# A change to a kernel

A Trainium2 kernel in Tile for eight cores. Each change is traced through the code before it is run; then its result is given, and at the end why.

## The reference

~~~python
import numpy as np
import jax
import jax.numpy as jnp
def _softmax(x, axis=-1):
    return jax.nn.softmax(x, axis=axis)
def _gelu(x):
    return jax.nn.gelu(x, approximate=True)
def _silu(x):
    return jax.nn.silu(x)
def _sigmoid(x):
    return jax.nn.sigmoid(x)
def _layernorm(x, axis=-1, eps=1e-05):
    m = jnp.mean(x, axis=axis, keepdims=True)
    v = jnp.var(x, axis=axis, keepdims=True)
    return (x - m) / jnp.sqrt(v + eps)
def _scatter_add(tgt, idx, src, axis=0):
    return tgt.at[idx].add(src)
def _segment_sum(src, seg, n):
    return jax.ops.segment_sum(src, seg, n)
kernel_name = 'mk_adaln_d1_jaxref_r4_f0587b'
def setup_float32(seed: int=0):
    np.random.seed(seed)
    _w = jnp.asarray
    def _L0_attn_setup():
        import jax, jax.numpy as jnp
        import numpy as np
        B, S, E, H, P = (2, 512, 256, 16, 512)
        HD = E // H
        key = jax.random.key(0)
        ks = jax.random.split(key, 10)
        std = E ** (-0.5)
        x = jax.random.normal(ks[0], (B, S, E), jnp.float32)
        Wq = jax.random.normal(ks[1], (E, E), jnp.float32) * std
        Wk = jax.random.normal(ks[2], (E, E), jnp.float32) * std
        Wv = jax.random.normal(ks[3], (E, E), jnp.float32) * std
        Wo = jax.random.normal(ks[4], (E, E), jnp.float32) * std
        rel_key = jax.random.normal(ks[5], (P, HD), jnp.float32) * 0.02
        z = jnp.zeros((E,), jnp.float32)
        return {'x': x, 'Wq': Wq, 'bq': z, 'Wk': Wk, 'bk': z, 'Wv': Wv, 'bv': z, 'Wo': Wo, 'bo': z, 'rel_key': rel_key}
    _L0_attn_in = _L0_attn_setup()
    def _L0_ffn_setup():
        import jax, jax.numpy as jnp
        import numpy as np
        B, S, D, O, E, K = (2, 512, 256, 256, 8, 2)
        key = jax.random.key(0)
        ks = jax.random.split(key, 6)
        def w(k, shape, fan_in):
            return jax.random.normal(k, shape, jnp.float32) * fan_in ** (-0.5)
        return {'x': jax.random.normal(ks[0], (B, S, D), jnp.float32), 'gate_w': w(ks[1], (E, D), D), 'gate_b': jnp.zeros((E,), jnp.float32), 'w1': w(ks[2], (E, D, O), D), 'b1': jnp.zeros((E, O), jnp.float32), 'w2': w(ks[3], (E, O, O), O), 'b2': jnp.zeros((E, O), jnp.float32), 'w3': w(ks[4], (E, O, O), O), 'b3': jnp.zeros((E, O), jnp.float32)}
    _L0_ffn_in = _L0_ffn_setup()
    _L0_c = _w((lambda *s: np.random.randn(*s).astype(np.float32) * 0.05)(4, 256))
    _L0_wmod = _w((lambda *s: np.random.randn(*s).astype(np.float32) * 0.05)(256, 6 * 256) * 256 ** (-0.5))
    _d = {'L0_attn_x': _L0_attn_in['x'], 'L0_attn_Wq': _L0_attn_in['Wq'], 'L0_attn_bq': _L0_attn_in['bq'], 'L0_attn_Wk': _L0_attn_in['Wk'], 'L0_attn_bk': _L0_attn_in['bk'], 'L0_attn_Wv': _L0_attn_in['Wv'], 'L0_attn_bv': _L0_attn_in['bv'], 'L0_attn_Wo': _L0_attn_in['Wo'], 'L0_attn_bo': _L0_attn_in['bo'], 'L0_attn_rel_key': _L0_attn_in['rel_key'], 'L0_ffn_gate_w': _L0_ffn_in['gate_w'], 'L0_ffn_gate_b': _L0_ffn_in['gate_b'], 'L0_ffn_w1': _L0_ffn_in['w1'], 'L0_ffn_b1': _L0_ffn_in['b1'], 'L0_ffn_w2': _L0_ffn_in['w2'], 'L0_ffn_b2': _L0_ffn_in['b2'], 'L0_ffn_w3': _L0_ffn_in['w3'], 'L0_ffn_b3': _L0_ffn_in['b3'], 'L0_c': _L0_c, 'L0_wmod': _L0_wmod}
    _x0 = _d['L0_attn_x']
    _d['L0_attn_x'] = jax.random.normal(jax.random.fold_in(jax.random.key(0), 1), (4, 2048, 256), dtype=_x0.dtype)
    del _x0
    return _d
def reference_float32(L0_attn_x, L0_attn_Wq, L0_attn_bq, L0_attn_Wk, L0_attn_bk, L0_attn_Wv, L0_attn_bv, L0_attn_Wo, L0_attn_bo, L0_attn_rel_key, L0_ffn_gate_w, L0_ffn_gate_b, L0_ffn_w1, L0_ffn_b1, L0_ffn_w2, L0_ffn_b2, L0_ffn_w3, L0_ffn_b3, L0_c, L0_wmod):
    def _L0_attn_ref(x, Wq, bq, Wk, bk, Wv, bv, Wo, bo, rel_key):
        import jax, jax.numpy as jnp
        import numpy as np
        B, S, E, H, P = (2, 512, 256, 16, 512)
        HD = E // H
        b, s, e = x.shape
        p, hd = rel_key.shape
        h = e // hd
        scale = hd ** (-0.5)
        def split_heads(t):
            return t.reshape(b, s, h, hd).transpose(0, 2, 1, 3)
        q = split_heads(x @ Wq + bq)
        k = split_heads(x @ Wk + bk)
        v = split_heads(x @ Wv + bv)
        scores = jnp.einsum('bhid,bhjd->bhij', q, k)
        rel = jnp.einsum('bhid,pd->bhip', q, rel_key)
        i = jnp.arange(s)[:, None]
        j = jnp.arange(s)[None, :]
        rel_idx = jnp.clip(j - i + p - 1, 0, p - 1)
        bias = jnp.take_along_axis(rel, jnp.broadcast_to(rel_idx[None, None], (b, h, s, s)), axis=3)
        causal = j <= i
        logits = jnp.where(causal[None, None], (scores + bias) * scale, -jnp.inf)
        attn = jax.nn.softmax(logits, axis=-1)
        out = jnp.einsum('bhij,bhjd->bhid', attn, v)
        out = out.transpose(0, 2, 1, 3).reshape(b, s, e)
        return out @ Wo + bo
    def _L0_ffn_ref(x, gate_w, gate_b, w1, b1, w2, b2, w3, b3):
        import jax, jax.numpy as jnp
        import numpy as np
        B, S, D, O, E, K = (2, 512, 256, 256, 8, 2)
        probs = jax.nn.softmax(x @ gate_w.T + gate_b, axis=-1)
        _, topi = jax.lax.top_k(probs, K)
        onehot = jax.nn.one_hot(topi, E, dtype=probs.dtype)
        cw = jnp.einsum('bske,bsk->bse', onehot, probs[..., :K])
        out = jnp.zeros(x.shape[:2] + (O,), x.dtype)
        for e in range(E):
            h = jax.nn.relu(x @ w1[e] + b1[e])
            h = jax.nn.relu(h @ w2[e] + b2[e])
            h = h @ w3[e] + b3[e]
            out = out + cw[..., e:e + 1] * h
        return out
    x = L0_attn_x
    mod = (_silu(L0_c) @ L0_wmod).reshape(L0_c.shape[0], 6, 1, -1)
    sa, ca, ga, sb, cb, gb = (mod[:, 0], mod[:, 1], mod[:, 2], mod[:, 3], mod[:, 4], mod[:, 5])
    ga = (2 * (ga >= 0) - 1) * jnp.maximum(jnp.abs(ga), 0.25)
    gb = (2 * (gb >= 0) - 1) * jnp.maximum(jnp.abs(gb), 0.25)
    h = _layernorm(x, axis=-1) * (1 + ca) + sa
    x = x + ga * _L0_attn_ref(h, L0_attn_Wq, L0_attn_bq, L0_attn_Wk, L0_attn_bk, L0_attn_Wv, L0_attn_bv, L0_attn_Wo, L0_attn_bo, L0_attn_rel_key)
    h = _layernorm(x, axis=-1) * (1 + cb) + sb
    x = x + gb * _L0_ffn_ref(h, L0_ffn_gate_w, L0_ffn_gate_b, L0_ffn_w1, L0_ffn_b1, L0_ffn_w2, L0_ffn_b2, L0_ffn_w3, L0_ffn_b3)
    return x
_drawn_inputs = setup_float32
def setup_float32(seed=0):
    import zlib
    import numpy as np
    out = dict(_drawn_inputs(seed))
    spreads = {'L0_attn_bq': (0.0, 2.0),
     'L0_attn_bk': (0.0, 2.0),
     'L0_attn_bv': (0.0, 0.305),
     'L0_attn_bo': (0.0, 0.323),
     'L0_ffn_gate_b': (0.0, 0.611),
     'L0_ffn_b1': (0.0, 2.0),
     'L0_ffn_b2': (0.0, 2.0),
     'L0_ffn_b3': (0.0, 0.8)}
    factors = {'L0_attn_rel_key': 53.731, 'L0_ffn_w1': 2.689}
    for name, (base, spread) in spreads.items():
        noise = np.random.default_rng([zlib.crc32(name.encode()), seed]).standard_normal(out[name].shape)
        drawn = base * np.exp(spread * noise) if base else spread * noise
        out[name] = jnp.asarray(drawn.astype(out[name].dtype))
    for name, factor in factors.items():
        out[name] = (out[name] * factor).astype(out[name].dtype)
    return out
def setup_inputs():
    return {k: jnp.asarray(v).astype(jnp.bfloat16) for k, v in setup_float32(0).items()}
def reference(**inputs):
    out = reference_float32(**{k: v.astype(jnp.float32) for k, v in inputs.items()})
    return jax.tree.map(lambda v: v.astype(jnp.bfloat16), out)
~~~

## The kernel

This version passes the check below.

~~~python
from collections import deque
import concourse.bass as bass
import concourse.tile as tile
from concourse import mybir
AF = mybir.ActivationFunctionType
ALU = mybir.AluOpType
BF = mybir.dt.bfloat16
F32 = mybir.dt.float32
U32 = mybir.dt.uint32
I32 = mybir.dt.int32
PSUM = bass.MemoryType.PSUM
NT = 8
EPS = 1e-5
BIG = 3.0e38
def input_shard_spec():
    b = ("core_a", "core_b")
    return {"L0_attn_x": (b, None, None), "L0_c": (b, None)}
def bc(ap, axis, n):
    a = ap.unsqueeze(axis)
    shape = list(a.shape)
    shape[axis] = n
    return a.to_broadcast(shape)
def kernel(tc, ins, outs):
    nc = tc.nc
    V, S, G, PE = nc.vector, nc.scalar, nc.gpsimd, nc.tensor
    x = ins["L0_attn_x"]
    out = outs[0]
    rho_sp = nc.sync.partition_id() % 2
    rho_pool = nc.gpsimd.partition_id() % 2
    rho_dve = nc.vector.partition_id() % 2
    from contextlib import ExitStack
    with ExitStack() as es:
        pool = lambda name, bufs, **k: es.enter_context(tc.tile_pool(name=name, bufs=bufs, **k))
        cst = pool("cst", 1)
        wk = pool("wk", 2)
        pn = pool("pn", 2)
        pf = pool("pf", 24)
        psS = pool("psS", 3, space=PSUM)
        psM = pool("psM", 2, space=PSUM)
        def ps(shape, dt=F32, name="m"):
            return psM.tile(shape, dt, name=name, tag="m")
        ev = [nc.dram_tensor(f"ev{t}", [128, 8, 256], BF) for t in range(NT)]
        cwd = [nc.dram_tensor(f"cwd{t}", [8, 128], BF) for t in range(NT)]
        es.enter_context(tc.manual_schedule(engines={PE.engine, S.engine, V.engine, G.engine}))
        xn = {}
        def load_x(t):
            a = wk.tile([128, 2, 256], BF, name="xn", tag="xn", bufs=3)
            nc.sync.dma_start(out=a[:], in_=x[0, 256 * t:256 * t + 256, :].rearrange("(b p) f -> p b f", p=128))
            xn[t] = a
        def load(nm, shape, src, pl=cst, eng=nc.sync, **kw):
            a = pl.tile(shape, BF, name=nm, **kw)
            eng.dma_start(out=a[:], in_=src)
            return a
        load_x(0)
        cT = load("cT", [128, 2], ins["L0_c"][0, :].rearrange("(k p) -> p k", p=128), eng=nc.scalar)
        wm_src = ins["L0_wmod"][:, :].rearrange("(k p) o -> p k o", p=128)
        wmc = [load("wmod0", [128, 2, 512], wm_src[:, :, 0:512], pf, nc.scalar, tag="F")]
        rk = ins["L0_attn_rel_key"]
        rkt = load("rkt", [128, 4, 16], rk[:, :].rearrange("(b p) d -> p b d", p=128))
        R0 = load("R0", [128, 16], rk[0:1, :].to_broadcast([128, 16]))
        wsrc = lambda nm: ins["L0_attn_" + nm][:, :].rearrange("(k p) o -> p k o", p=128)
        Wk = load("Wk", [128, 2, 256], wsrc("Wk"))
        Wq = load("Wq", [128, 2, 256], wsrc("Wq"), eng=nc.scalar)
        bqT = load("bqT", [128, 2], ins["L0_attn_bq"][:].rearrange("(j p) -> p j", p=128), eng=nc.scalar)
        Wv = load("Wv", [128, 2, 256], wsrc("Wv"))
        load_x(1)
        NB = 34
        stk = cst.tile([NB, 128], BF, name="stk")
        nc.sync.dma_start(out=stk[0:16, :], in_=ins["L0_ffn_b1"][:, :].rearrange("e (k p) -> (e k) p", p=128))
        nc.sync.dma_start(out=stk[16:32, :], in_=ins["L0_ffn_b2"][:, :].rearrange("e (k p) -> (e k) p", p=128))
        nc.sync.dma_start(out=stk[32:34, :], in_=ins["L0_attn_bv"][:].rearrange("(k p) -> k p", p=128))
        for i in (1, 2):
            wmc.append(load(f"wmod{i}", [128, 2, 512], wm_src[:, :, 512 * i:512 * i + 512], pf, tag="F"))
        Wo = load("Wo", [128, 2, 256], wsrc("Wo"))
        bo = load("bo", [128, 256], ins["L0_attn_bo"][None, :].to_broadcast([128, 256]))
        xo = cst.tile([128, NT, 256], BF, name="xo")
        nc.sync.dma_start(
            out=xo[:].unsqueeze(2),
            in_=x[0].rearrange("(t n two) f -> n t two f", two=2, t=NT)[:, :, bass.ds(rho_sp, 1), :])
        load_x(2)
        gw = load("gw", [8, 256], ins["L0_ffn_gate_w"][:, :])
        gb8 = load("gb8", [128, 8], ins["L0_ffn_gate_b"][None, :].to_broadcast([128, 8]))
        W = {}
        for i in (1, 2, 3):
            W[i] = cst.tile([128, 8, 2, 256], BF, name=f"w{i}")
            for e in range(0, 8, 2):
                nc.sync.dma_start(out=W[i][:, e:e + 2],
                                  in_=ins[f"L0_ffn_w{i}"][e:e + 2].rearrange("e (k p) o -> p e k o", p=128))
        b3 = load("b3", [8, 256], ins["L0_ffn_b3"][:, :])
        def wmod(k, lo, n):
            assert lo % 512 + n <= 512
            return wmc[lo // 512][:, k, lo % 512:lo % 512 + n]
        idf = cst.tile([128, 128], F32, name="idf")
        V.memset(idf[:], 1.0)
        G.affine_select(out=idf[:], in_=idf[:], pattern=[[-1, 128]], compare_op=ALU.is_equal, fill=0.0,
                        base=0, channel_multiplier=1)
        idb = cst.tile([128, 128], BF, name="idb")
        G.tensor_copy(idb[:], idf[:])
        mhalf = cst.tile([128, 2], F32, name="mhalf")
        V.memset(mhalf[:], -0.5)
        ii = cst.tile([128, 1], I32, name="ii")
        G.iota(ii[:], pattern=[[0, 1]], base=0, channel_multiplier=1)
        i2 = cst.tile([128, 1], I32, name="i2")
        V.tensor_scalar(i2[:], ii[:], 4, 1, ALU.logical_shift_right, ALU.bitwise_and)
        par = cst.tile([128, 2], F32, name="par")
        for c in range(2):
            V.tensor_scalar(par[:, c:c + 1], i2[:], c, None, ALU.is_equal)
        RTp = cst.tile([128, 832], BF, name="RTp")
        V.memset(RTp[:, 0:160], 0.0)
        V.memset(RTp[:, 672:832], 0.0)
        sel8 = cst.tile([128, 8, 8, 16], BF, name="sel8")
        G.tensor_copy(sel8[:], bc(idb[:].rearrange("p (i d) -> p i d", d=16), 2, 8))
        i3 = cst.tile([128, 1], I32, name="i3")
        V.tensor_scalar(i3[:], ii[:], 4, None, ALU.logical_shift_right)
        i4 = cst.tile([128, 16, 8], I32, name="i4")
        G.iota(i4[:], pattern=[[0, 16], [1, 8]], base=0, channel_multiplier=0)
        mask8 = cst.tile([128, 128], BF, name="mask8")
        V.tensor_tensor(mask8[:], i3[:].to_broadcast([128, 128]), i4[:].rearrange("p a b -> p (a b)"), ALU.is_equal)
        def late_early():
            W0 = cst.tile([128, 130], F32, name="W0")
            G.memset(W0[:], 1.0)
            G.affine_select(out=W0[:], in_=W0[:], pattern=[[1, 130]], compare_op=ALU.is_ge, fill=0.0,
                            base=0, channel_multiplier=-1)
            G.tensor_copy(msk[:], W0[:, bass.ds(rho_pool, 64, 2)])
            for b0, b1 in ((0, 2), (2, 16)):
                G.memset(Vh[:, b0:b1, :, 16:17], 1.0)
                G.memset(Vh[:, b0:b1, 16, 0:16], 0.0)
            G.iota(iota8[:], pattern=[[1, 8]], base=0, channel_multiplier=0, allow_small_or_imprecise_dtypes=True)
        msk = cst.tile([128, 64], BF, name="msk")
        Kt = cst.tile([128, 2, 2048], BF, name="Kt")
        Vt = cst.tile([128, 16, 17 * 17], BF, name="Vt")
        Vh = Vt[:].rearrange("p b (h d) -> p b h d", d=17)
        iota8 = cst.tile([128, 8], F32, name="iota8")
        silb = cst.tile([128, 2], BF, name="silb")
        mA = cst.tile([128, 4], F32, name="mA")
        T = cst.tile([128, 768], BF, name="T")
        QZ, B8 = {}, {}
        def modmm(p, lo, n):
            for m in range(n):
                for k in range(2):
                    PE.matmul(p[:, m:m + 1], wmod(k, lo + 128 * m, 128), silb[:, k:k + 1],
                              start=(k == 0), stop=(k == 1))
        def ln(srcs, dst, t0=False):
            nb = len(srcs)
            mv = wk.tile([128, nb, 2], F32, name="mv", tag="mv", bufs=3)
            for b in range(nb):
                st = wk.tile([128, 6], F32, name="st", tag="st", bufs=4)
                V.bn_stats(st[:], srcs[b])
                V.bn_aggr(mv[:, b, :], st[:])
            ve = wk.tile([128, nb], F32, name="ve", tag="ve", bufs=3)
            rs = wk.tile([128, nb], F32, name="rs", tag="rs", bufs=3)
            G.tensor_scalar(ve[:], mv[:, :, 1], EPS, None, ALU.add)
            G.tensor_tensor(rs[:], ve[:], mhalf[:, 0:nb], ALU.pow)
            def fin():
                for b in range(nb):
                    V.tensor_scalar(dst[b], srcs[b], mv[:, b, 0:1], rs[:, b:b + 1], ALU.subtract, ALU.mult)
            return fin
        def proj_tasks(t):
            st = {}
            first = t == 0
            def a():
                if t + 2 < NT and t > 0:
                    load_x(t + 2)
                xh = wk.tile([128, 2, 256], BF, name="xh", tag="xh")
                st["fin"] = ln([xn[t][:, b, :] for b in range(2)], [xh[:, b, :] for b in range(2)])
                st["xh"] = xh
            def a2():
                st["fin"]()
            def b():
                xh = st["xh"]
                p = ps([128, 2, 2, 128], BF, name="pxT")
                for k in range(2):
                    for b in range(2):
                        PE.transpose(p[:, k, b, :], xh[:, b, 128 * k:128 * k + 128], idb[:])
                hT = wk.tile([128, 2, 256], BF, name="hT", tag="hT")
                for k in range(2):
                    src = p[:, k].rearrange("p b n -> p (b n)")
                    if first and k == 1:
                        S.activation(hT[:, k, :], src, AF.Identity, bias=mA[:, k:k + 1], scale=mA[:, 2 + k:3 + k])
                    else:
                        V.tensor_scalar(hT[:, k, :], src, mA[:, 2 + k:3 + k], mA[:, k:k + 1], ALU.mult, ALU.add)
                hq = wk.tile([128, 2, 128], BF, name="hq", tag="hq")
                V.tensor_copy(hq[:], hT[:, :, bass.ds(rho_dve, 128, 2)])
                st["hT"], st["hq"] = hT, hq
            def kk():
                hT = st["hT"]
                p = ps([128, 2, 256], name="pK")
                for j in range(2):
                    for k in range(2):
                        PE.matmul(p[:, j, :], Wk[:, k, 128 * j:128 * j + 128], hT[:, k, :],
                                  start=(k == 0), stop=(k == 1))
                if first:
                    S.copy(Kt[:, :, 256 * t:256 * t + 256], p[:])
                else:
                    V.tensor_copy(Kt[:, :, 256 * t:256 * t + 256], p[:])
            def q():
                hq = st["hq"]
                p = ps([128, 2, 128], name="pQ")
                for j in range(2):
                    for k in range(2):
                        PE.matmul(p[:, j, :], Wq[:, k, 128 * j:128 * j + 128], hq[:, k, :], start=(k == 0), stop=(k == 1))
                Q = wk.tile([128, 2, 128], BF, name="Q", tag="Q")
                V.tensor_tensor(Q[:], p[:], bc(bqT[:], 2, 128), ALU.add)
                st["Q"] = Q
                QZ[t] = wk.tile([128, 2, 2, 128], BF, name="QZ", tag="QZ")
                for c in range(2):
                    V.tensor_scalar(QZ[t][:, c], Q[:], par[:, c:c + 1], None, ALU.mult)
            def s8(r):
                def f():
                    if r == 0:
                        B8[t] = wk.tile([128, 4, 2, 2, 128], BF, name="B8", tag="B8")
                    p = ps([128, 2, 256], name="pS8")
                    for c in range(2):
                        PE.matmul(p[:, c, :], sel8[:, 2 * r + c].rearrange("p a d -> p (a d)"),
                                  st["Q"][:].rearrange("p j n -> p (j n)"), start=True, stop=True)
                    V.tensor_tensor(B8[t][:, r].rearrange("p c j n -> p (c j) n"),
                                    p[:].rearrange("p c (j n) -> p (c j) n", j=2), bc(mask8[:], 1, 4), ALU.mult)
                return f
            def v():
                hT = st["hT"]
                p = ps([128, 2, 256], name="pV")
                for b in range(2):
                    for k in range(2):
                        PE.matmul(p[:, b, :], hT[:, k, 128 * b:128 * b + 128], Wv[:, k, :],
                                  start=(k == 0), stop=(k == 1))
                V.tensor_copy(Vh[:, 2 * t:2 * t + 2, 0:16, 0:16], p[:].rearrange("p b (h d) -> p b h d", h=16))
            return [(a, 0.0), (a2, 0.0), (b, 0.3), (q, .25)], [(kk, .45), (s8(0), .23), (s8(1), .23), (v, .45), (s8(2), .23), (s8(3), .23)]
        PN, PF = {}, {}
        def steps(t):
            nn = min(5, 2 * t + 1)
            out = [("far", kb) for kb in range(2 * t - 4)]
            out.append(("half", nn))
            return out + [("near", d) for d in range(nn - 1, -1, -1)]
        def scores(t, kind, i):
            s = [psS.tile([128, 2, 4, 128], F32, name="s", tag="s") for _ in range(2)]
            if kind == "far":
                ops = [(i, slice(0, 128), slice(0, 128))]
            else:
                ops = [(2 * t + u - i, slice(64 * u, 64 * u + 64), slice(64 - 64 * u, 128 - 64 * u))
                       for u in ([1] if kind == "half" else [1, 0])]
            bias = kind == "near" or (kind == "half" and i <= 4)
            for j in range(2):
                for kb, qs, os in ops:
                    for r in range(4):
                        PE.matmul(s[r // 2][:, r % 2].rearrange("p (c j) n -> p c j n", c=2)[:, :, j, os],
                                  Kt[32 * r:32 * r + 32, j, 128 * kb:128 * kb + 128],
                                  QZ[t][32 * r:32 * r + 32, :, j, qs],
                                  start=(j == 0 and kb == ops[0][0]), stop=not bias, tile_position=(32 * r, 0),
                                  skip_group_check=True)
            if bias:
                for a in range(8):
                    w0 = 640 - 16 * a - 128 * i
                    for r in range(4):
                        o = s[r // 2][:, r % 2].rearrange("p m (u n) -> p m u n", u=2)
                        b = B8[t][:, r].rearrange("p c j (u n) -> p (c j) u n", u=2)
                        for u in ([1] if kind == "half" else [None]):
                            if u is None:
                                PE.matmul(o[:, :, :, 8 * a:8 * a + 8], T[:, w0:w0 + 128], b[:, :, ::-1, 8 * a:8 * a + 8],
                                          start=False, stop=True, skip_group_check=True)
                            else:
                                PE.matmul(o[:, :, 0, 8 * a:8 * a + 8], T[:, w0:w0 + 128], b[:, :, 1, 8 * a:8 * a + 8],
                                          start=False, stop=True, skip_group_check=True)
            for X in range(2):
                if kind == "far":
                    pt = pf.tile([128, 8, 128], BF, name="F", tag="F")
                    PF.setdefault((t, i), []).append(pt)
                    S.activation(pt[:].rearrange("p a n -> p (a n)"), s[X][:].rearrange("p r m n -> p (r m n)"),
                                 AF.Exp, scale=0.25)
                    continue
                if (t, X) not in PN:
                    PN[t, X] = pn.tile([128, 8, 6 * 128], BF, name="N", tag="N")
                dst = PN[t, X]
                src = s[X][:].rearrange("p r m n -> p (r m) n")
                if kind == "half":
                    S.activation(dst[:, :, 128 * i + 64:128 * i + 128], src[:, :, 0:64], AF.Exp, scale=0.25)
                else:
                    S.activation(dst[:, :, 128 * i + 64:128 * i + 192], src, AF.Exp, scale=0.25)
                    if i == 0:
                        v = dst[:, :, 64:192].rearrange("p a (u n) -> p a u n", u=2)
                        V.tensor_tensor(v, v, bc(bc(msk[:], 1, 2), 1, 8), ALU.mult)
        OT = {}
        def pv_tasks(t):
            def f(m):
                def g():
                    c, j = m // 2, m % 2
                    if m == 0:
                        OT[t] = wk.tile([128, 4, 128], BF, name="OT", tag="OT")
                    o = ps([128, 128], name="pO")
                    top = 2 * t + 1
                    for kb in range(top + 1):
                        far = kb < 2 * t - 4
                        qs = slice(64, 128) if kb == top else slice(0, 128)
                        for r in range(4):
                            h = 8 * j + 2 * r + c
                            if far:
                                mov = PF[t, kb][r // 2][:, 4 * (r % 2) + m, :]
                            else:
                                sl = top - kb
                                mov = PN[t, r // 2][:, 4 * (r % 2) + m, 128 * sl + qs.start:128 * sl + 128]
                            PE.matmul(o[32 * r:32 * r + 32, qs], Vt[:, kb, 17 * h:17 * h + 32], mov,
                                      start=(kb == 0), stop=(kb >= top - 1), tile_position=(0, 32 * r),
                                      skip_group_check=True)
                    V.tensor_copy(OT[t][:, m, :], o[:])
                return g
            return [(f(m), .2 + .06 * (2 * t + 2)) for m in range(4)]
        D = {}
        def late_consts():
            def a():
                p = ps([128, NB], BF, name="pst")
                PE.transpose(p[:], stk[:], idb[0:NB, 0:NB])
                bT = cst.tile([128, NB], BF, name="bT")
                V.tensor_copy(bT[:], p[:])
                D["bT"] = bT
                p = ps([128, 4], name="pmB")
                modmm(p, 768, 4)
                mB = cst.tile([128, 4], F32, name="mB")
                V.tensor_copy(mB[:, 0:2], p[:, 0:2])
                V.tensor_scalar(mB[:, 2:4], p[:, 2:4], 1.0, None, ALU.add)
                D["mB"] = mB
            def gate(nm, lo):
                def f():
                    p = ps([128, 256], name="pg")
                    for k in range(2):
                        PE.matmul(p[:], silb[:, k:k + 1].to_broadcast([128, 128]), wmod(k, lo, 256),
                                  start=(k == 0), stop=(k == 1))
                    s = wk.tile([128, 256], F32, name="gs", tag="gs", bufs=1)
                    V.tensor_scalar(s[:], p[:], 0.0, None, ALU.is_ge)
                    g = cst.tile([128, 256], F32, name=nm)
                    V.scalar_tensor_tensor(g[:], p[:], 0.25, s[:], ALU.max, ALU.mult)
                    V.tensor_scalar(s[:], p[:], 0.0, None, ALU.is_lt)
                    a = wk.tile([128, 256], F32, name="gabs", tag="gabs", bufs=1)
                    V.scalar_tensor_tensor(a[:], p[:], -0.25, s[:], ALU.min, ALU.mult)
                    G.tensor_tensor(g[:], g[:], a[:], ALU.add)
                    D[nm] = g
                return f
            def b():
                bT = D["bT"]
                p = ps([128, 256], name="pbo")
                for k in range(2):
                    PE.matmul(p[:], bT[:, 32 + k:33 + k].to_broadcast([128, 128]), Wo[:, k, :],
                              start=(k == 0), stop=(k == 1))
                s = wk.tile([128, 256], F32, name="bos", tag="gs", bufs=1)
                V.tensor_tensor(s[:], p[:], bo[:], ALU.add)
                D["gbo"] = cst.tile([128, 256], F32, name="gbo")
                V.tensor_tensor(D["gbo"][:], s[:], D["ga"][:], ALU.mult)
                p = ps([128, 2, 8], BF, name="pgw")
                for k in range(2):
                    PE.transpose(p[:, k, :], gw[:, 128 * k:128 * k + 128], idb[0:8, 0:8])
                D["gwT"] = cst.tile([128, 2, 8], F32, name="gwT")
                V.tensor_copy(D["gwT"][:], p[:])
            return [(a, .6), (gate("ga", 512), .3), (b, .4), (gate("gb", 1280), .3)]
        def late_moe():
            def a():
                bT = D["bT"]
                nb1 = cst.tile([128, 8, 2], BF, name="nb1")
                V.tensor_scalar(nb1[:].rearrange("p e k -> p (e k)"), bT[:, 0:16], -1.0, None, ALU.mult)
                D["nb1"] = nb1
                p = ps([128, 8, 2], name="pb2")
                for e in range(8):
                    for m in range(2):
                        for k in range(2):
                            PE.matmul(p[:, e, m:m + 1], W[2][:, e, k, 128 * m:128 * m + 128],
                                      bT[:, 2 * e + k:2 * e + k + 1], start=(k == 0), stop=(k == 1))
                b2p = cst.tile([128, 8, 2], F32, name="b2p")
                V.tensor_tensor(b2p[:].rearrange("p e m -> p (e m)"), p[:].rearrange("p e m -> p (e m)"),
                                bT[:, 16:32], ALU.add)
                nb2 = cst.tile([128, 8, 2], F32, name="nb2")
                V.tensor_scalar(nb2[:], b2p[:], -1.0, None, ALU.mult)
                D["nb2"] = nb2
                ZB = cst.tile([128, 8, 2, 8], BF, name="ZB")
                G.memset(ZB[:], 0.0)
                for e in range(8):
                    G.tensor_copy(ZB[:, e, :, e], b2p[:, e, :])
                D["ZB"] = ZB
            def b():
                p = ps([8, 256], name="pb3")
                for e in range(8):
                    for k in range(2):
                        PE.matmul(p[:], D["ZB"][:, e, k, :], W[3][:, e, k, :],
                                  start=(e == 0 and k == 0), stop=(e == 7 and k == 1))
                b3p = cst.tile([8, 256], BF, name="b3p")
                V.tensor_tensor(b3p[:], p[:], b3[:], ALU.add)
                D["b3p"] = b3p
            return [(a, 1.8), (b, 1.7)]
        X2, H2, CWB, CWT = {}, {}, {}, {}
        def post_tasks(t):
            st = {}
            def a():
                p = ps([128, 2, 2, 4, 32], BF, name="pOt")
                for m in range(4):
                    PE.transpose(p[:, m // 2, m % 2].rearrange("p r c -> p (r c)"), OT[t][:, m, :], idb[:])
                rl = wk.tile([128, 2, 2, 4], F32, name="rl", tag="rl")
                V.reciprocal(rl[:].rearrange("p c j r -> p (c j) r"), p[:, :, :, :, 16].rearrange("p c j r -> p (c j) r"))
                at = wk.tile([128, 2, 4, 2, 16], BF, name="at", tag="at")
                for j in range(2):
                    V.tensor_tensor(at[:, j].rearrange("p r c d -> p c r d"), p[:, :, j, :, 0:16],
                                    bc(rl[:, :, j], 3, 16), ALU.mult)
                st["at"] = at
                xb = wk.tile([128, 256], F32, name="xb", tag="xb")
                G.tensor_tensor(xb[:], xo[:, t, :], D["gbo"][:], ALU.add)
                st["xb"] = xb
            def b():
                af = st["at"][:].rearrange("p j r c d -> p (j r c d)")
                p = ps([128, 2, 128], BF, name="paT")
                for k in range(2):
                    PE.transpose(p[:, k, :], af[:, 128 * k:128 * k + 128], idb[:])
                aT = wk.tile([128, 2, 128], BF, name="aT", tag="aT")
                V.tensor_copy(aT[:], p[:])
                st["aT"] = aT
            def c():
                p = ps([128, 256], name="pWo")
                for k in range(2):
                    PE.matmul(p[:], st["aT"][:, k, :], Wo[:, k, :], start=(k == 0), stop=(k == 1))
                tmp = wk.tile([128, 256], F32, name="tmp", tag="tmp", bufs=1)
                V.tensor_tensor(tmp[:], p[:], D["ga"][:], ALU.mult)
                X2[t] = wk.tile([128, 256], F32, name="x2", tag="x2", bufs=6)
                V.tensor_tensor(X2[t][:], tmp[:], st["xb"][:], ALU.add)
                xh = wk.tile([128, 256], F32, name="xh2", tag="xh2")
                st["fin"] = ln([X2[t][:]], [xh[:]])
                st["xh"] = xh
            def c2():
                st["fin"]()
            def d():
                p = ps([128, 2, 128], name="ph2")
                for k in range(2):
                    PE.transpose(p[:, k, :], st["xh"][:, 128 * k:128 * k + 128], idf[:])
                h32 = wk.tile([128, 2, 128], F32, name="h32", tag="h32")
                for k in range(2):
                    V.tensor_scalar(h32[:, k, :], p[:, k, :], D["mB"][:, 2 + k:3 + k], D["mB"][:, k:k + 1],
                                    ALU.mult, ALU.add)
                g0, n, _ = grp[t]
                if t == g0:
                    H2[g0] = wk.tile([128, 2, 256], BF, name="h2T", tag="h2T", bufs=3)
                G.tensor_copy(H2[g0][:, :, 128 * (t - g0):128 * (t - g0) + 128], h32[:])
                st["h32"] = h32
            def e():
                p = ps([128, 8], name="pgate")
                for k in range(2):
                    PE.matmul(p[:], st["h32"][:, k, :], D["gwT"][:, k, :], start=(k == 0), stop=(k == 1))
                lg = wk.tile([128, 8], F32, name="lg", tag="lg")
                V.tensor_tensor(lg[:], p[:], gb8[:], ALU.add)
                mx = wk.tile([128, 8], F32, name="mx", tag="mx")
                V.max(mx[:], lg[:])
                nm = wk.tile([128, 1], F32, name="nm", tag="nm")
                V.tensor_scalar(nm[:], mx[:, 0:1], -1.0, None, ALU.mult)
                ix = wk.tile([128, 8], U32, name="ix", tag="ix")
                V.max_index(ix[:], mx[:], lg[:])
                ixf = wk.tile([128, 2], F32, name="ixf", tag="ixf")
                V.tensor_copy(ixf[:], ix[:, 0:2])
                ex = wk.tile([128, 8], F32, name="ex", tag="ex")
                sm = wk.tile([128, 1], F32, name="sm", tag="sm")
                S.activation(ex[:], lg[:], AF.Exp, bias=nm[:], accum_out=sm[:])
                st.update(ex=ex, sm=sm, ixf=ixf)
            def e2():
                ex, sm, ixf = st["ex"], st["sm"], st["ixf"]
                rc = wk.tile([128, 1], F32, name="rc", tag="rc")
                V.reciprocal(rc[:], sm[:])
                pr = wk.tile([128, 2], F32, name="pr", tag="pr")
                V.tensor_scalar(pr[:], ex[:, 0:2], rc[:], None, ALU.mult)
                c1 = wk.tile([128, 8], F32, name="c1", tag="c1")
                V.tensor_scalar(c1[:], iota8[:], ixf[:, 0:1], pr[:, 0:1], ALU.is_equal, ALU.mult)
                c2 = wk.tile([128, 8], F32, name="c2", tag="c2")
                V.tensor_scalar(c2[:], iota8[:], ixf[:, 1:2], pr[:, 1:2], ALU.is_equal, ALU.mult)
                cw = wk.tile([128, 8], BF, name="cw", tag="cw")
                V.tensor_tensor(cw[:], c1[:], c2[:], ALU.add)
                st["cw"] = cw
            def f():
                p = ps([8, 128], BF, name="pcw")
                PE.transpose(p[:], st["cw"][:], idb[:])
                CWT[t] = wk.tile([8, 128], BF, name="cwT", tag="cwT", bufs=8)
                V.tensor_copy(CWT[t][:], p[:])
                g0, n, _ = grp[t]
                if t == g0:
                    CWB[g0] = wk.tile([128, 8, 256], BF, name="cwb", tag="cwb", bufs=2)
                nc.sync.dma_start(out=cwd[t][:, :], in_=CWT[t][:])
                nc.sync.dma_start(out=CWB[g0][:, :, 128 * (t - g0):128 * (t - g0) + 128],
                                  in_=cwd[t][:, :].unsqueeze(0).to_broadcast([128, 8, 128]))
            return [(a, .4), (b, .2), (c, .3), (c2, 0.), (d, .5), (e, .2), (e2, 0.), (f, .1)]
        grp = {}
        for g0, n in ((0, 2), (2, 2), (4, 2), (6, 1), (7, 1)):
            for t in range(g0, g0 + n):
                grp[t] = (g0, n, 2 // n)
        def moe_tasks(t0):
            _, n, ne = grp[t0]
            nt = 128 * n
            h1, h2 = {}, {}
            def layer(i, e0, src):
                p = ps([128, ne, 2, nt], name=f"pl{i}")
                for ee in range(ne):
                    for m in range(2):
                        for k in range(2):
                            PE.matmul(p[:, ee, m, :], W[i][:, e0 + ee, k, 128 * m:128 * m + 128], src(ee, k),
                                      start=(k == 0), stop=(k == 1))
                return p[:].rearrange("p e m n -> p (e m) n")
            def relu(dst, p, nb, e0):
                V.tensor_tensor(dst[:].rearrange("p e m n -> p (e m) n"), p,
                                bc(nb[:, e0:e0 + ne, :].rearrange("p e m -> p (e m)"), 2, nt), ALU.max)
            def l1(e0):
                def f():
                    p = layer(1, e0, lambda ee, k: H2[t0][:, k, 0:nt])
                    h1[e0] = wk.tile([128, ne, 2, nt], BF, name="h1", tag="h1", bufs=4)
                    relu(h1[e0], p, D["nb1"], e0)
                return f
            def l2(e0):
                def f():
                    p = layer(2, e0, lambda ee, k: h1[e0][:, ee, k, :])
                    hh = wk.tile([128, ne, 2, nt], BF, name="hh", tag="hh", bufs=2)
                    relu(hh, p, D["nb2"], e0)
                    h2[e0] = wk.tile([128, ne, 2, nt], BF, name="h2", tag="h2", bufs=9)
                    G.tensor_tensor(h2[e0][:], hh[:], bc(CWB[t0][:, e0:e0 + ne, 0:nt], 2, 2), ALU.mult)
                return f
            st = {}
            def l3(t, part):
                ts = slice(128 * (t - t0), 128 * (t - t0) + 128)
                def f():
                    if part == 0:
                        st[t] = ps([128, 256], name="pl3")
                    p = st[t]
                    for e in range(4 * part, 4 * part + 4):
                        for k in range(2):
                            PE.matmul(p[:], h2[e // ne * ne][:, e % ne, k, ts], W[3][:, e, k, :],
                                      start=(e == 0 and k == 0), stop=False)
                    if part == 0:
                        return
                    PE.matmul(p[:], CWT[t][:], D["b3p"][:], start=False, stop=True)
                    y = wk.tile([128, 256], F32, name="y", tag="y", bufs=1)
                    V.tensor_tensor(y[:], p[:], D["gb"][:], ALU.mult)
                    mine = wk.tile([128, 256], BF, name="mine", tag="mine")
                    V.tensor_tensor(mine[:], y[:], X2[t][:], ALU.add)
                    st["mine", t] = mine
                return f
            def send(t):
                def f():
                    inc = cc.remote_dma_broadcast_einops(ev[t][:, :, :], st["mine", t][:], remote_sem=cc.sems[t],
                                                         repeat="R p f -> S p R f")
                    cc.wait_inc(cc.sems[t], inc, acquire=[ev[t][:, :, :]])
                    nc.sync.dma_start(
                        out=out[:, 256 * t:256 * t + 256, :].rearrange("b (p r) f -> p b r f", r=2),
                        in_=ev[t][:, :, :].rearrange("p (b r) f -> p b r f", r=2))
                return f
            C = .46
            E = list(range(0, 8, ne))
            q = [(l1(E[0]), C), (l1(E[1]), C)]
            for i in range(2, len(E)):
                q += [(l1(E[i]), C), (l2(E[i - 2]), C)]
            q += [(l2(E[-2]), C), (l2(E[-1]), C)]
            for t in range(t0, t0 + n):
                q += [(l3(t, 0), .9), (l3(t, 1), .95), (send(t), 0.)]
            return q
        th = cst.tile([128, 2], F32, name="th")
        S.activation(th[:], cT[:], AF.Tanh, scale=0.5)
        sil = cst.tile([128, 2], F32, name="sil")
        pr0, pr1 = proj_tasks(0), proj_tasks(1)
        pr0, qr0 = pr0
        pr1, qr1 = pr1
        pr0[0][0]()
        V.tensor_scalar(sil[:], th[:], 1.0, 0.5, ALU.add, ALU.mult)
        V.tensor_tensor(silb[:], sil[:], cT[:], ALU.mult)
        pr0[1][0]()
        p = ps([128, 4], name="pmA")
        modmm(p, 0, 4)
        V.tensor_copy(mA[:, 0:2], p[:, 0:2])
        V.tensor_scalar(mA[:, 2:4], p[:, 2:4], 1.0, None, ALU.add)
        NTd = wk.tile([128, 4, 8, 16], BF, name="NTd", tag="NTd", bufs=1)
        V.tensor_tensor(NTd[:], bc(rkt[:], 2, 8), bc(bc(R0[:], 1, 8), 1, 4), ALU.subtract)
        p = ps([128, 4, 128], BF, name="pT")
        for b in range(4):
            PE.transpose(p[:, b, :], NTd[:, b].rearrange("p a d -> p (a d)"), idb[:])
        S.copy(RTp[:, 160:672], p[:].rearrange("p b n -> p (b n)"))
        for c in range(8):
            nc.sync.dma_start(out=T[16 * c:16 * c + 16, :],
                              in_=RTp[16 * c:16 * c + 16, bass.ds(31 - 2 * c - rho_sp, 768)])
        pr0[2][0]()
        pr0[3][0]()
        qr0[0][0]()
        for i in (1, 2, 4, 5):
            qr0[i][0]()
        pr1[0][0]()
        late_early()
        cc = es.enter_context(tc.collective(replica_groups=[list(range(8))], shared_outs=[ev[t][:, :, :] for t in range(NT)], sems=NT))
        moe, pv, post, proj, proj2, late = deque(), deque(), deque(), deque(), deque(), deque()
        proj2.append(qr0[3])
        proj.extend(pr1[1:])
        pend2 = qr1
        SLOT = 2.0
        for t in range(NT):
            todo = steps(t)
            nfar = max(0, 2 * t - 4)
            if t > 0:
                pv.extend(pv_tasks(t - 1))
                post.extend(post_tasks(t - 1))
                if t > 1:
                    proj2.extend(pend2)
                    pend2 = []
                if t + 1 < NT:
                    a, b = proj_tasks(t + 1)
                    proj.extend(a)
                    if t > 1:
                        pend2 = b
                    else:
                        proj.extend(b)
            else:
                proj.extend(pend2)
                pend2 = []
            if t == 1:
                late.extend(late_consts())
            if t == 2:
                late.extend(late_moe())
            def run(q):
                f, c = q.popleft()
                f()
                used[0] += c
            for i, (kind, arg) in enumerate(todo):
                used = [0.0]
                if kind != "far":
                    while pv:
                        run(pv)
                if kind == "near" or (kind == "half" and arg <= 4):
                    while proj2 and t > 0:
                        run(proj2)
                scores(t, kind, arg)
                left = len(todo) - i
                budget = SLOT - {"far": .35, "half": .35, "near": 1.4}[kind]
                for _ in range(-(-len(proj2) // max(1, nfar + 1 - i))):
                    run(proj2)
                if pv:
                    run(pv)
                    while pv and used[0] + pv[0][1] < budget:
                        run(pv)
                for _ in range(-(-len(proj) // left)):
                    run(proj)
                if post and not pv and not (late and t == 1):
                    run(post)
                    if len(post) > left:
                        run(post)
                if late:
                    run(late)
                while moe and used[0] + .5 * moe[0][1] < budget:
                    run(moe)
                    if post and not pv and used[0] < budget and len(post) > left:
                        run(post)
            for q in (proj, pv, late, post):
                while q:
                    run(q)
            if t > 0 and grp[t - 1][0] + grp[t - 1][1] == t:
                moe.extend(moe_tasks(grp[t - 1][0]))
        pv.extend(pv_tasks(NT - 1))
        post.extend(post_tasks(NT - 1))
        while pv:
            pv.popleft()[0]()
        while post or moe:
            if post:
                post.popleft()[0]()
            for _ in range(2):
                if moe:
                    moe.popleft()[0]()
        for f, _ in moe_tasks(NT - 1):
            f()
~~~

## The check

Each version is built for the chip and then run in the instruction-level simulator with its race detector on. The run must end, and the outputs must be finite and agree with the reference within bounds. A version can fail by a data race, a semaphore race, a deadlock, NaN or inf, wrong values, a read of memory that it has not written, or a refusal by the build. The simulator fills memory that was never written with NaN and refuses most reads of bytes that still belong to an earlier tile. Tile gives a tile its slot at its first write; tiles of one tag take their slots in the order in which the code first writes them, while other ready work may be reordered; a deadlock over slots is found when the kernel is built.

## Change 1, to the kernel above

~~~diff
--- before.py
+++ after.py
@@ -63,33 +63,34 @@
         Wq = load("Wq", [128, 2, 256], wsrc("Wq"), eng=nc.scalar)
         bqT = load("bqT", [128, 2], ins["L0_attn_bq"][:].rearrange("(j p) -> p j", p=128), eng=nc.scalar)
         Wv = load("Wv", [128, 2, 256], wsrc("Wv"))
-        load_x(1)
         NB = 34
-        stk = cst.tile([NB, 128], BF, name="stk")
-        nc.sync.dma_start(out=stk[0:16, :], in_=ins["L0_ffn_b1"][:, :].rearrange("e (k p) -> (e k) p", p=128))
-        nc.sync.dma_start(out=stk[16:32, :], in_=ins["L0_ffn_b2"][:, :].rearrange("e (k p) -> (e k) p", p=128))
-        nc.sync.dma_start(out=stk[32:34, :], in_=ins["L0_attn_bv"][:].rearrange("(k p) -> k p", p=128))
-        for i in (1, 2):
-            wmc.append(load(f"wmod{i}", [128, 2, 512], wm_src[:, :, 512 * i:512 * i + 512], pf, tag="F"))
-        Wo = load("Wo", [128, 2, 256], wsrc("Wo"))
-        bo = load("bo", [128, 256], ins["L0_attn_bo"][None, :].to_broadcast([128, 256]))
-        xo = cst.tile([128, NT, 256], BF, name="xo")
-        nc.sync.dma_start(
-            out=xo[:].unsqueeze(2),
-            in_=x[0].rearrange("(t n two) f -> n t two f", two=2, t=NT)[:, :, bass.ds(rho_sp, 1), :])
-        load_x(2)
-        gw = load("gw", [8, 256], ins["L0_ffn_gate_w"][:, :])
-        gb8 = load("gb8", [128, 8], ins["L0_ffn_gate_b"][None, :].to_broadcast([128, 8]))
-        W = {}
-        for i in (1, 2, 3):
-            W[i] = cst.tile([128, 8, 2, 256], BF, name=f"w{i}")
-            for e in range(0, 8, 2):
-                nc.sync.dma_start(out=W[i][:, e:e + 2],
-                                  in_=ins[f"L0_ffn_w{i}"][e:e + 2].rearrange("e (k p) o -> p e k o", p=128))
-        b3 = load("b3", [8, 256], ins["L0_ffn_b3"][:, :])
         def wmod(k, lo, n):
             assert lo % 512 + n <= 512
             return wmc[lo // 512][:, k, lo % 512:lo % 512 + n]
+        L, W = {}, {}
+        def bulk_loads():
+            load_x(1)
+            stk = L['stk'] = cst.tile([NB, 128], BF, name="stk")
+            nc.sync.dma_start(out=stk[0:16, :], in_=ins["L0_ffn_b1"][:, :].rearrange("e (k p) -> (e k) p", p=128))
+            nc.sync.dma_start(out=stk[16:32, :], in_=ins["L0_ffn_b2"][:, :].rearrange("e (k p) -> (e k) p", p=128))
+            nc.sync.dma_start(out=stk[32:34, :], in_=ins["L0_attn_bv"][:].rearrange("(k p) -> k p", p=128))
+            for i in (1, 2):
+                wmc.append(load(f"wmod{i}", [128, 2, 512], wm_src[:, :, 512 * i:512 * i + 512], pf, tag="F"))
+            Wo = L['Wo'] = load("Wo", [128, 2, 256], wsrc("Wo"))
+            bo = L['bo'] = load("bo", [128, 256], ins["L0_attn_bo"][None, :].to_broadcast([128, 256]))
+            xo = L['xo'] = cst.tile([128, NT, 256], BF, name="xo")
+            nc.sync.dma_start(
+                out=xo[:].unsqueeze(2),
+                in_=x[0].rearrange("(t n two) f -> n t two f", two=2, t=NT)[:, :, bass.ds(rho_sp, 1), :])
+            load_x(2)
+            gw = L['gw'] = load("gw", [8, 256], ins["L0_ffn_gate_w"][:, :])
+            gb8 = L['gb8'] = load("gb8", [128, 8], ins["L0_ffn_gate_b"][None, :].to_broadcast([128, 8]))
+            for i in (1, 2, 3):
+                W[i] = cst.tile([128, 8, 2, 256], BF, name=f"w{i}")
+                for e in range(0, 8, 2):
+                    nc.sync.dma_start(out=W[i][:, e:e + 2],
+                                      in_=ins[f"L0_ffn_w{i}"][e:e + 2].rearrange("e (k p) o -> p e k o", p=128))
+            b3 = L['b3'] = load("b3", [8, 256], ins["L0_ffn_b3"][:, :])
         idf = cst.tile([128, 128], F32, name="idf")
         V.memset(idf[:], 1.0)
         G.affine_select(out=idf[:], in_=idf[:], pattern=[[-1, 128]], compare_op=ALU.is_equal, fill=0.0,
@@ -226,6 +227,7 @@
                 V.tensor_copy(Vh[:, 2 * t:2 * t + 2, 0:16, 0:16], p[:].rearrange("p b (h d) -> p b h d", h=16))
             return [(a, 0.0), (a2, 0.0), (b, 0.3), (q, .25)], [(kk, .45), (s8(0), .23), (s8(1), .23), (v, .45), (s8(2), .23), (s8(3), .23)]
         PN, PF = {}, {}
+        deferred = []
         def steps(t):
             nn = min(5, 2 * t + 1)
             out = [("far", kb) for kb in range(2 * t - 4)]
@@ -248,9 +250,9 @@
                                   start=(j == 0 and kb == ops[0][0]), stop=not bias, tile_position=(32 * r, 0),
                                   skip_group_check=True)
             if bias:
-                for a in range(8):
+                for a, r in [(a, 2 * X + r) for X in range(2) for a in range(8) for r in range(2)]:
                     w0 = 640 - 16 * a - 128 * i
-                    for r in range(4):
+                    if True:
                         o = s[r // 2][:, r % 2].rearrange("p m (u n) -> p m u n", u=2)
                         b = B8[t][:, r].rearrange("p c j (u n) -> p (c j) u n", u=2)
                         for u in ([1] if kind == "half" else [None]):
@@ -277,7 +279,7 @@
                     S.activation(dst[:, :, 128 * i + 64:128 * i + 192], src, AF.Exp, scale=0.25)
                     if i == 0:
                         v = dst[:, :, 64:192].rearrange("p a (u n) -> p a u n", u=2)
-                        V.tensor_tensor(v, v, bc(bc(msk[:], 1, 2), 1, 8), ALU.mult)
+                        deferred.append(lambda v=v: V.tensor_tensor(v, v, bc(bc(msk[:], 1, 2), 1, 8), ALU.mult))
         OT = {}
         def pv_tasks(t):
             def f(m):
@@ -447,6 +449,9 @@
                 V.max_index(ix[:], mx[:], lg[:])
                 ixf = wk.tile([128, 2], F32, name="ixf", tag="ixf")
                 V.tensor_copy(ixf[:], ix[:, 0:2])
+                st.update(lg=lg, nm=nm, ixf=ixf)
+            def e1():
+                lg, nm, ixf = st["lg"], st["nm"], st["ixf"]
                 ex = wk.tile([128, 8], F32, name="ex", tag="ex")
                 sm = wk.tile([128, 1], F32, name="sm", tag="sm")
                 S.activation(ex[:], lg[:], AF.Exp, bias=nm[:], accum_out=sm[:])
@@ -475,7 +480,10 @@
                 nc.sync.dma_start(out=cwd[t][:, :], in_=CWT[t][:])
                 nc.sync.dma_start(out=CWB[g0][:, :, 128 * (t - g0):128 * (t - g0) + 128],
                                   in_=cwd[t][:, :].unsqueeze(0).to_broadcast([128, 8, 128]))
-            return [(a, .4), (b, .2), (c, .3), (c2, 0.), (d, .5), (e, .2), (e2, 0.), (f, .1)]
+            def g():
+                if grp[t][0] + grp[t][1] == t + 1:
+                    moe.extend(moe_tasks(grp[t][0]))
+            return [(a, .4), (b, .2), (c, .3), (c2, 0.), (d, .5), (e, .2), (e1, 0.), (e2, 0.), (f, .1), (g, 0.)]
         grp = {}
         for g0, n in ((0, 2), (2, 2), (4, 2), (6, 1), (7, 1)):
             for t in range(g0, g0 + n):
@@ -575,6 +583,8 @@
         qr0[0][0]()
         for i in (1, 2, 4, 5):
             qr0[i][0]()
+        bulk_loads()
+        stk, Wo, bo, xo, gw, gb8, b3 = (L[n] for n in ('stk', 'Wo', 'bo', 'xo', 'gw', 'gb8', 'b3'))
         pr1[0][0]()
         late_early()
         cc = es.enter_context(tc.collective(replica_groups=[list(range(8))], shared_outs=[ev[t][:, :, :] for t in range(NT)], sems=NT))
@@ -618,12 +628,15 @@
                 if kind == "near" or (kind == "half" and arg <= 4):
                     while proj2 and t > 0:
                         run(proj2)
+                late_ops, deferred[:] = deferred[:], []
                 scores(t, kind, arg)
+                for f in late_ops:
+                    f()
                 left = len(todo) - i
-                budget = SLOT - {"far": .35, "half": .35, "near": 1.4}[kind]
+                budget = SLOT - {"far": .35, "half": .35, "near": 1.2}[kind]
                 for _ in range(-(-len(proj2) // max(1, nfar + 1 - i))):
                     run(proj2)
-                if pv:
+                if pv and i > 0:
                     run(pv)
                     while pv and used[0] + pv[0][1] < budget:
                         run(pv)
@@ -639,11 +652,11 @@
                     run(moe)
                     if post and not pv and used[0] < budget and len(post) > left:
                         run(post)
-            for q in (proj, pv, late, post):
+            for q in (proj, late):
                 while q:
                     run(q)
-            if t > 0 and grp[t - 1][0] + grp[t - 1][1] == t:
-                moe.extend(moe_tasks(grp[t - 1][0]))
+        for f in deferred:
+            f()
         pv.extend(pv_tasks(NT - 1))
         post.extend(post_tasks(NT - 1))
         while pv:
@@ -654,5 +667,3 @@
             for _ in range(2):
                 if moe:
                     moe.popleft()[0]()
-        for f, _ in moe_tasks(NT - 1):
-            f()
~~~

### Trace

1. Hunks in order.
   - Load block: from `load_x(1)` on, the loads move into `bulk_loads()`. It touches xn (3 slots), stk, wmod1/2 (tag F), Wo, bo, xo, gw, gb8, W, b3.
   - `deferred = []` is new.
   - Bias loop: order changes from (a, r) to (X, a, r). It touches PSUM tag "s".
   - Diagonal mask: the V multiply on PN becomes a lambda kept in `deferred`.
   - `e` is split into `e` and `e1`. A new task `g` extends moe.
   - `bulk_loads()` is called before `pr1[0][0]()`, with names unpacked from L.
   - Main loop: `late_ops` is taken before `scores` and run after it. The near term taken off `SLOT` in `budget` is 1.2. `if pv and i > 0`. End of t drains only proj and late. Leftover `deferred` runs after the loop. The trailing moe loop is gone.

2. Does any read precede its moved load? Before the call, `modmm(p, 0, 4)` uses columns 0 to 511, which is `wmc[0]`, loaded early. `pr0` uses Wk, Wq, bqT, Wv and `xn[0]`, all still loaded early. `pr1[0][0]()` reads `xn[1]`, loaded by `load_x(1)` just before it. The closures name stk, Wo, bo, xo, gw, gb8 and b3, which are kernel locals bound by the tuple line before any of them runs. W is filled in place. `load_x(3)` inside `pr1`'s `a` takes the slot of `xn[0]`, whose readers were issued in `pr0`. All names have their writer first.

3. Does the new bias order alter a sum? The comprehension yields X=0, a=0..7, r=0,1, then X=1, r=2,3. For each r every a still appears once, with the same `w0` and columns. All j=0/1 score matmuls, which carry the `start` flag, still come earlier on PE. These bias matmuls all have `start=False`, so none clears bits. The sums are over the same terms.

4. Where does the mask now stand relative to its reader? The reader is `pv_tasks(t)`, `mov = PN[t, r // 2][:, 4 * (r % 2) + m, 128 * sl + qs.start:128 * sl + 128]`. For kb=top, sl=0 reads columns 64:128. For kb=top-1, sl=1 reads 128:256. The mask covers `dst[:, :, 64:192]`, so both of its halves are read by PV.

5. First trip, t=0: `steps(0)` has nn=1, giving ("half",1), ("near",0). At ("near",0) `scores` appends two lambdas, X=0 and X=1. No further step of t=0 exists. The end-of-t loop drains proj and late only. The `for f in deferred` line is indented with `pv.extend(pv_tasks(NT - 1))`, outside the t loop, so it does not run here. Two masks are pending.

6. t=1: `pv.extend(pv_tasks(0))`. `steps(1)` has `range(-2)`, so no far step; the first entry is ("half",3). At i=0 the body first meets `if kind != "far": while pv: run(pv)`. All four PV tasks of t=0 are issued here. Only afterwards comes `late_ops, deferred[:] = deferred[:], []`, then `scores`, then the masks. The `i > 0` guard stands on the later PV site and does not cover this drain.

7. Could the dependency tracking reorder this? Tile orders by access history in trace order. The PV matmuls read PN[0] after the Exp writes (RAW), and the mask writes PN[0] later (WAR). So the mask is made to wait for the matmuls, never the reverse. The order is enforced, hence no race, but the PV sees unmasked exponentials.

8. t=2: `range(0)` is also empty, so the first entry is ("half",5) and PV of t=1 is drained before the masks of t=1. At t=3, `range(2)` gives far 0 first: at i=0 the drain is skipped, `scores` and `late_ops` run, the PV site needs i>0, so PV(2) follows its masks. A middle trip, t=5, has 6 far steps and goes the same way. For t=7 the masks run after the loop, before the final PV. The faulty tiles are t=0 and t=1 only.

9. How large is the effect? In the diagonal blocks, `msk` zeroes keys later than the query. Unmasked, a query of tile 0 or 1 takes in up to 127 later keys of its 128-key block. The row sum comes from the ones column of Vh in the same product, so it stays consistent and finite: a non-causal softmax. For token 0 the right answer is its own v alone, while the computed one averages about 128 values. The gates `ga` have magnitude at least 0.25, and the error also enters the MoE routing. That covers 512 of 2048 positions in each batch. The scores of future keys use the same K and Q, with the bias zero-padded in RTp, so no overflow appears from the printed code.

10. Does the late mask deadlock with the slots of tag N? `pn` has 2 slots. PN[1, 0]'s first Exp on ScalarE needs PN[0, 0] released, and that release depends on the mask, which is traced after the Exp. On VectorE the mask's predecessors are the OT copies of PV(0) and earlier work; `scores(1, "half", 3)` adds no VectorE op. So VectorE reaches the mask without needing that Exp, the slot frees, and ScalarE proceeds. No cycle.

11. Does undrained post or moe stall slots? OT has 2 slots, so OT[2] needs post(0).a. At t=2 post holds 20 tasks over 6 steps at two per step, so post(0) and post(1).a are issued before PV(2) at t=3. In t=1, `not (late and t == 1)` holds post back through all four steps, since late has four tasks; gbo exists by t=2. At t=2 `late_moe` is drained at the end of t; group 0's moe tasks come only from `g` of post(1), and 12 post pops at t=2 do not reach it. X2 (6) and cwb (2) depend on moe progress, which the exact pop counts fix; roughly three or more moe tasks fit per light step, and nothing found there closes a cycle. This part is an estimate.

12. Does `e1` or `g` lose work? `ex`, `sm` and `ixf` reach `st` before `e2`. `g` fires for t=1, 3, 5, 6 and 7, once per group; the one for t=7 runs inside `while post or moe`, so the removed final loop is replaced.

13. Weighing: the certain fault on every schedule is the mask issued after PV at t=0 and t=1, since neither t=1 nor t=2 opens with a far step. It is ordered and finite, so it should show only in comparison. The remaining doubt is a slot stall from the post/moe lag. The forecast is wrong values.

Verdict before the run: it gives wrong values (chance of passing: 3 in 100).

### Result

The version gave wrong values.

~~~text
AssertionError: relative error 2.856737e-02 > 2e-2
assert 0.028567370304352576 < 0.02
~~~

## Trying a fix

Steps 5 to 8 found it: at t=1 and t=2 `while pv: run(pv)` issues PV of tiles 0 and 1 before `late_ops` holds their `msk` multiplies. Step 9's unmasked keys give the relative error 0.028567 against 0.02. The pending masks must precede that drain; far-first trips can keep their deferral.

~~~diff
--- before.py
+++ after.py
@@ -624,4 +624,6 @@
                 used = [0.0]
                 if kind != "far":
+                    while deferred:
+                        deferred.pop(0)()
                     while pv:
                         run(pv)
~~~

With the masks traced before the drain, PV of tiles 0 and 1 reads masked exponentials. From t=3 a far step opens the trip and PV needs `i > 0`, so those masks already stand first; tile 7 is masked after the loop. No tile, slot or matmul is added. The masks wait only for earlier Exp writes, so no cycle arises. The failing run already ended with finite outputs; a second value fault behind the first is the small remaining risk. Chance of passing: 94 in 100.

The patched version passed the check.

The run confirms the order: the patched version, not run on a chip, passes with every mask traced before the PV that reads it. The patch cures the fault. It gives up the deferral past `scores` for tiles 0 and 1 and keeps it for the others. Multiplying at once inside `scores` for t < 2 would serve as well. The pass proves none of the change's other hunks alone. The masks wait not only for the Exp writes but also for the Pool copy that fills `msk`; that copy is traced before the loop, so it closes no cycle either.

## Why change 1 failed

Tile orders accesses as they are traced: a read traced before a write gets the old data, and the write waits. The rule comes from its dependency tracking, so the late mask is neither a race nor an error by itself. Before the change the multiply stood inside `scores`, ahead of any PV task of its tile. A chip would compute the same wrong softmax, since the program orders it so (not run).

The trace in hindsight. The forecast of wrong values was right. Step 6 decided it, and step 8 holds in limiting the fault to two tiles. Step 11 has one false line, "At t=2 `late_moe` is drained at the end of t": its two tasks run through `if late: run(late)` at i=0 and i=1, and nothing is left for the end. Its 20 post tasks and 12 pops recount correctly. Step 9 counts 512 positions among those that can take in later keys; it is 508, since the last position of each of the four 128-key blocks has no later key in its block. Step 3 is loose: `start` is set only where `j == 0 and kb == ops[0][0]`, but the order it relies on holds. "roughly three or more moe tasks fit per light step" was a guess, as the step admits. The first result settles the doubts of steps 10 and 11: the build and the run ended without a deadlock. The pass of the patched version shows that the check finds no second fault behind the first.

To carry over. When an in-place update is deferred to a later loop step, trace every place that drains the consumer queue, including the first step of iterations whose leading phase is empty, and check that the update is issued before any drain that can issue a reader of its data.
